# Causal self-attention, cross-attention, feed-forward and top-two mixture of experts

A Trainium2 kernel in raw Bass, and a series of changes to it. Each change is traced through the code, then its result is given.

The kernel takes 16 row tiles of 128 rows through self-attention, cross-attention, a feed-forward block and a routed expert stage; fp32 operands are split into fp16 high and low parts, and each product of split operands is three matmuls. In the self-attention loop PE forms scores in `ps[0]` to `ps[3]`, VectorE takes maxima and sums, ScalarE applies the exponential, and PE transposes the probabilities through `psT` and multiplies by the values into `psO`. The `l0_` steps normalise four blocks of four tiles and transpose them through `ps[2]` and `ps[3]` into `yT`, starting ahead of that loop and interleaved with its first iterations. Weights pass through a two-slot `stage` buffer: the sync engine loads a piece, ScalarE writes its high part and VectorE its low part. Each engine has its own program, and named semaphores with explicit counts are the only order between engines.

## The inputs

The reference program's inputs, by name, type and shape:

~~~text
x: float32 [1, 2048, 256]
ctx_1024: float32 [1, 1601, 256]
L0_xattn_w1: float32 [256, 1024]
L0_xattn_b1: float32 [1024]
L0_xattn_w2: float32 [1024, 256]
L0_xattn_b2: float32 [256]
L0_xattn_g1: float32 [256]
L0_xattn_beta1: float32 [256]
L0_xattn_g2: float32 [256]
L0_xattn_beta2: float32 [256]
L0_xattn_g3: float32 [256]
L0_xattn_beta3: float32 [256]
L0_ffn_wg: float32 [8, 256]
L0_ffn_w1: float32 [8, 512, 256]
L0_ffn_w3: float32 [8, 512, 256]
L0_ffn_w2: float32 [8, 256, 512]
~~~

## The kernel

This version passes the check below. Parts that the changes do not touch are left out, as marked.

~~~python
import numpy as np
import concourse.bass as bass
from concourse import mybir
from contextlib import ExitStack
F32, F16, U32, I32 = mybir.dt.float32, mybir.dt.float16, mybir.dt.uint32, mybir.dt.int32
ALU = mybir.AluOpType
ACT = mybir.ActivationFunctionType
X = mybir.AxisListType.X
P = 128
S, D = 2048, 256
L = 1601
DFF = 1024
NE, NI = 8, 512
TOP = 2
NT = S // P
KD = D // P
NZ = -(-L // P)
ZR = L - (NZ - 1) * P
KF = DFF // P
KI = NI // P
CH = 4 * P
TB = 4
NB = NT // TB
def full_tiles(blocks):
    return -(-(blocks * TB * TOP * P - NE * (P - 1)) // P)
PHASES = ((NB - 2, 0, full_tiles(NB - 2)),
          (NB - 1, full_tiles(NB - 2), full_tiles(NB - 1)),
          (NB, full_tiles(NB - 1), (TOP * S + NE * (P - 1)) // P))
EPS = 1e-5
WS = 64.0
SM = float(D) ** -0.5
MASKED = -60000.0
NP = KD * 2 + KI * D // CH
NJ = (TOP * S + NE * (P - 1)) // P
BL = NT
LISTS = (NE - 1) * BL + NJ
PW = 832
PARTS = ((0, 0), (0, 1), (1, 0))
def xattn_ffn_moe(nc, x, z, zT, w1, w2, wgT, we, b1, rows, out):
    with ExitStack() as ctx:
        def sb(name, shape, dt=F32):
            return ctx.enter_context(nc.sbuf_tensor(name, shape, dt))
        def sem(name):
            return ctx.enter_context(nc.semaphore(name))
        hrow = nc.dram_tensor("hrow", (S + P, 2 * D), F16, kind="Internal").ap()
        lists = nc.dram_tensor("lists", (LISTS * P, 2), U32, kind="Internal").ap()
# ... lines 47 to 67 left out
        NA = NE * NP * 2 * CH
# ... lines 69 to 97 left out
        qT = sb("qT", [P, 2, 2, KD, P], F16)
        zero = qT[:].rearrange("p q a k c -> p (q a k c)")[:, :2 * D]
        u = sb("u", [P, 2, D])
        nrm = sb("nrm", [P, 2, D])
# ... lines 102 to 120 left out
        slotf = sb("slotf", [P, TOP, TB])
        slots = sb("slots", [P, TOP, NT], U32)
        recs = sb("recs", [P, NT, TOP, 2], U32)
        ntile = sb("ntile", [P, NE])
        icum = sb("icum", [P, NE])
# ... lines 126 to 129 left out
        def inside(buf, at, shape, dt=F32):
            n = int(np.prod(shape[1:]))
            v = buf[:].rearrange("p a b -> p (a b)")[:, at:at + n].bitcast(dt)
            names = " ".join("abc"[:len(shape) - 1])
            return v.rearrange(f"p ({names}) -> p {names}", **{k: d for k, d in zip("abc", shape[1:])})
        fill = inside(qst, 0, [P, LISTS, 2], U32)
        lg = inside(u, 0, [P, TB, NE])
        top = inside(u, 32, [P, TB, 8])
        topi = inside(u, 64, [P, TB, 8], U32)
        oh = inside(u, 96, [P, TOP, TB, NE])
        slot = inside(u, 160, [P, TB, NE])
# ... lines 141 to 145 left out
        tabf = inside(qst, 0, [P, 2, NJ])
        tab = inside(qst, 2 * NJ, [P, 2, NJ], U32)
        rec = inside(qst, 4 * NJ, [P, NJ, 2], U32)
        ps = [ctx.enter_context(nc.psum_tensor(f"ps{n}", [P, CH], F32)) for n in range(8)]
        psT = ps[4:6]
        psO = ps[6:8]
        names = """vec_in b1_in x_in0 x_in1 x_in2 x_in3 consts fill_made stage_in0 stage_in1 st_hi st_lo
            l0_stat l0_agg l0_var l0_rstd l0_nrm l0_vhi l0_vlo l0_tr l0_hi l0_lo
            s_scores s_cmax s_nmax s_bias s_exp s_tr s_hi s_lo s_pv s_rsum s_rinv s_u s_stat s_agg s_var
            s_rstd s_nrm s_gam s_y
# ... lines 156 to 164 left out
        def wide(n, a=None):
            return (lambda q: stage[:, q, :n]) if a is None else \
                   (lambda q: stage[:, q, :n].rearrange("p (a n) -> p a n", a=a))
        pieces = []
        for t in range(0, NZ - 1, 2):
            pieces.append((z[t * P:(t + 2) * P, :].rearrange("(a p) d -> p a d", p=P), wide(2 * D, 2),
                           zs[:, 0, t:t + 2, :], zs[:, 1, t:t + 2, :], 1.0))
        pieces.append((z[(NZ - 1) * P:L, :], lambda q: stage[:ZR, q, :D], zs[:ZR, 0, NZ - 1, :],
                       zs[:ZR, 1, NZ - 1, :], 1.0))
        for k in range(KD):
            for a, b in ((0, L // 2), (L // 2, L)):
                pieces.append((zT[k * P:(k + 1) * P, a:b], wide(b - a), zTs[:, 0, k, a:b], zTs[:, 1, k, a:b], 1.0))
        for k in range(KD):
            for a in range(0, DFF, CH):
                pieces.append((w1[k * P:(k + 1) * P, a:a + CH], wide(CH), w1s[:, 0, k, a:a + CH],
                               w1s[:, 1, k, a:a + CH], WS))
        for k in range(0, KF, 2):
            pieces.append((w2[k * P:(k + 2) * P, :].rearrange("(a p) d -> p a d", p=P), wide(2 * D, 2),
                           w2s[:, 0, k:k + 2, :], w2s[:, 1, k:k + 2, :], WS))
        pieces.append((wgT.rearrange("(k p) e -> p k e", p=P), wide(KD * NE, KD), wgs[:, 0], wgs[:, 1], WS))
        def expert_piece(n):
            return (we[n, :, :] if isinstance(n, int) else we[bass.ds(n, 1), :, :].rearrange("a p c -> p (a c)"),
                    wide(CH), ew[:, n, 0, :], ew[:, n, 1, :], WS)
        N_SELF = 2 * NT - 4
        first = 2 * NP
        for n in range(first, first + N_SELF - len(pieces)):
            pieces.append(expert_piece(n))
        second = n + 1
        assert first >= FREE0
        LAST = 2 * NP - 1
        assert second - 1 + NT - 1 < FREE1
        rest = list(range(second + NT - 1, NE * NP))
        def wait(eng, name, n):
            eng.wait_ge(sm[name], n)
        def split_load(sp, piece, g, q):
            sp.wait_ge(sm["st_lo"], g - 1) if not (isinstance(g, int) and g < 2) else None
            sp.dma_start(piece[1](q), piece[0]).then_inc(sm[f"stage_in{q}"], 16)
        def split_hi(act_, piece, g, q):
            act_.wait_ge(sm[f"stage_in{q}"], 8 * (g - q) + 16)
            nc.scalar.activation(piece[2], piece[1](q), ACT.Copy, scale=piece[4]).then_inc(sm["st_hi"], 1)
        def split_lo(dve, piece, g, q):
            dve.wait_ge(sm["st_hi"], g + 1)
            nc.vector.scalar_tensor_tensor(piece[3], piece[1](q), piece[4], piece[2], ALU.mult,
                                           ALU.subtract).then_inc(sm["st_lo"], 1)
        def split_cross(fn, eng, s):
            if isinstance(s, int) and s > LAST:
                g = N_SELF + LAST + s
                fn(eng, expert_piece(s + (second - 1)), g, g % 2)
                return
            if isinstance(s, int) and s == 0:
                fn(eng, expert_piece(0), N_SELF, 0)
                return
            fn(eng, expert_piece(s), 2 * s + (N_SELF - 1), 1)
            fn(eng, expert_piece(s + (second - 1)), 2 * s + N_SELF, 0)
        G_FF = N_SELF + LAST + NT
        per = -(-len(rest) // NB)
        def split_ff(fn, eng, j, some=None):
            for m, n in enumerate(rest[j * per:(j + 1) * per]):
                g = G_FF + j * per + m
                if some is None or m in some:
                    fn(eng, expert_piece(n), g, g % 2)
        def bridge_dve():
            nc.vector.memset(bridge[:, 0:1], 0.0)
        def bridge_pool(col):
            nc.gpsimd.tensor_tensor(bridge[:, col:col + 1], expo[:, 0:1], expo[:, 0:1], ALU.mult)
        def chunk_of(i):
            return -(-(i + 1) // 4)
        EARLY = 4
        S_CH = [0]
        for i in range(NT):
            S_CH.append(S_CH[-1] + chunk_of(i))
        C_CH = -(-L // CH)
        CW = [CH] * (C_CH - 1) + [L - CH * (C_CH - 1)]
        L0_STATS = {0: 2, 2: 3}
        L0_NORM = {1: 2, 3: 3}
        L0_TRANS = {0: 1, 2: 2, 4: 3}
        L0_VLO = {1: 1, 3: 2, 5: 3}
        SPLITS = [0, 0] + [2] * (NT - 2)
        RANKS2_AT, H_AT, LOGITS_AT, RANKS_AT = 2, 4, 6, 8
        E_LOOP = RANKS_AT + 2
        LOOP = (2, NT - 4)
        def psY(j):
            return psT if j else ps[2:4]
        block = ctx.enter_context(nc.Block())
        def store_x1(sp, j):
            wait(sp, "n_x1", j + 1)
            sp.dma_start(out[j * TB * P:(j + 1) * TB * P, :].rearrange("(m p) d -> p m d", p=P),
                         y[:, j * TB:(j + 1) * TB, :]).then_inc(sm["x1_out"], 16)
        def store_h(sp, j):
            wait(sp, "m_hlo", j + 1)
            sp.dma_start(hrow[j * TB * P:(j + 1) * TB * P, :].rearrange("(m p) c -> p m c", p=P),
                         hs.rearrange("p m a d -> p m (a d)")).then_inc(sm["h_out"], 16)
        @block.sync
        def _(sp):
            def load_x(b, name):
                sp.dma_start(xin[:, b % 2], x[b * TB * P:(b + 1) * TB * P, :].rearrange("(m p) d -> p m d", p=P)
                             ).then_inc(sm[name + str(b % 2)], 16)
            for b in range(NB):
                sp.dma_start(y[:, b * TB:(b + 1) * TB, :],
                             x[b * TB * P:(b + 1) * TB * P, :].rearrange("(m p) d -> p m d", p=P)
                             ).then_inc(sm[f"x_in{b}"], 16)
            split_load(sp, pieces[0], 0, 0)
            split_load(sp, pieces[1], 1, 1)
            sp.dma_start(vec[:].rearrange("p a d -> p (a d)"), rows[:5 * D].partition_broadcast(P)).then_inc(sm["vec_in"], 16)
            sp.dma_start(b1c[:], b1).then_inc(sm["b1_in"], 16)
            wait(sp, "fill_made", 3)
            sp.dma_start(lists.rearrange("(p r) c -> p (r c)", p=P), fill.rearrange("p r c -> p (r c)")
                         ).then_inc(sm["fill_out"], 16)
            sp.dma_start(hrow[S:S + P, :], zero).then_inc(sm["fill_out"], 16)
            sp.dma_start(out[S:S + P, :], zero.bitcast(F32)).then_inc(sm["fill_out"], 16)
            for g in range(2, N_SELF):
                split_load(sp, pieces[g], g, g % 2)
            split_cross(split_load, sp, 0)
            split_cross(split_load, sp, 1)
            wait(sp, "s_y", NT)
            sp.dma_start(vec[:, 0:2, :].rearrange("p a d -> p (a d)"), rows[5 * D:].partition_broadcast(P)
                         ).then_inc(sm["vec_in"], 16)
# ... lines 282 to 288 left out
            def load_rec(n, q):
                at = sp.value_load(tab[0:1, 1, bass.ds(n, 1)], min_val=0, max_val=LISTS - 1)
                sp.dma_start(rec[:, n, :], lists[bass.ds(at * P, P), :]).then_inc(sm[f"rec_in{q}"], 16)
# ... lines 292 to 321 left out
        def _(pool):
            g = nc.gpsimd
            inc = lambda r: r.then_inc(sm["consts"], 1)
            inc(g.memset(ident[:], 0.0))
            inc(g.memset(ident16[:], 0.0))
# ... lines 327 to 329 left out
            inc(g.memset(tri[:], 1.0))
            wait(pool, "consts", 6)
            for t in (ident, ident16):
                inc(g.affine_select(out=t[:], in_=t[:], compare_op=ALU.not_equal, fill=1.0, base=0,
                                    pattern=[[-1, P]], channel_multiplier=1))
            inc(g.affine_select(out=mask[:], in_=mask[:], compare_op=ALU.is_ge, fill=MASKED, base=0,
                                pattern=[[-1, P]], channel_multiplier=1))
            def l0_rstd(b):
                wait(pool, "l0_var", b + 1)
                g.tensor_tensor(rstd4[:], veps4[:], expo[:], ALU.pow).then_inc(sm["l0_rstd"], 1)
            def l0_vlo(b):
                wait(pool, "l0_vhi", b + 1)
                g.tensor_tensor(yv[:, 1, b * TB:(b + 1) * TB, :], y[:, b * TB:(b + 1) * TB, :],
                                yv[:, 0, b * TB:(b + 1) * TB, :], ALU.subtract).then_inc(sm["l0_vlo"], 1)
# ... lines 344 to 346 left out
            iota = lambda o, pat, base=0, mult=0: inc(g.iota(o, pattern=pat, base=base, channel_multiplier=mult,
                                                             allow_small_or_imprecise_dtypes=True))
            inc(g.affine_select(out=tri[:], in_=tri[:], compare_op=ALU.is_gt, fill=0.0, base=0,
                                pattern=[[1, P]], channel_multiplier=-1))
            iota(iota8[:], [[1, NE]])
# ... lines 352 to 355 left out
            iota(recs[:].rearrange("p t c w -> p t (c w)"), [[P, NT], [0, 2 * TOP]], 0, 1)
            iota(fill, [[1, LISTS], [0, 2]], 0, LISTS)
            inc(g.memset(tri8[:], 1.0))
            wait(pool, "consts", 18)
            inc(g.affine_select(out=tri8[:], in_=tri8[:], compare_op=ALU.is_ge, fill=0.0, base=0,
                                pattern=[[1, NE], [-1, NE]], channel_multiplier=0))
            def ln_rstd(pre, i, q):
                pool.wait_ge(sm[pre + "var"], i + 1)
                g.tensor_tensor(rstd[:, q, :], veps[:, q, :], expo[:, 0:1], ALU.pow).then_inc(sm[pre + "rstd"], 1)
# ... lines 365 to 378 left out
            for i in range(1, NT):
                if i - 1 in L0_STATS:
                    l0_rstd(L0_STATS[i - 1])
                ln_rstd("s_", i - 1, (i - 1) % 2)
                ln_affine("s_", i - 1, (i - 1) % 2, 0)
                if i in L0_VLO:
                    l0_vlo(L0_VLO[i])
                if i == NT - 3:
                    wait(pool, "fill_out", 48)
# ... lines 388 to 393 left out
            def c_step(i, q):
                if not isinstance(i, int) or i + 3 < NT:
                    q_stage(i + 3, 1 - q)
                ln_rstd("c_", i, q)
                ln_affine("c_", i, q, 2)
# ... lines 399 to 406 left out
            def bc(row, n=TB):
                return vec[:, row, :].unsqueeze(1).broadcast_to([P, n, D])
            def blk(j):
                return y[:, j * TB:(j + 1) * TB, :]
            def x_beta(j):
                wait(pool, f"x2_in{j % 2}", 16 * (j // 2 + 1))
                g.tensor_tensor(xin[:, j % 2], xin[:, j % 2], bc(1), ALU.add).then_inc(sm["f_xb"], 1)
            def y_b2(j):
                wait(pool, "f_ytr", j + 1)
                g.tensor_tensor(blk(j), blk(j), bc(4), ALU.add).then_inc(sm["n_yb"], 1)
            def rstd_of(pre, j):
                wait(pool, pre + "var", j + 1)
                g.tensor_tensor(rstd4[:], veps4[:], expo[:], ALU.pow).then_inc(sm[pre + "rstd"], 1)
# ... lines 420 to 442 left out
            def phase_of(n):
                return [p for p, (_, n0, n1) in enumerate(PHASES) if n0 <= n < n1][0]
            def rows_of(p):
                return PHASES[p][0] * TB * P if p < 2 else S + P
# ... lines 447 to 462 left out
            def recs_loaded(p):
                for q in range(4):
                    wait(pool, f"rec_in{q}", 16 * ((PHASES[p][2] - q + 3) // 4))
# ... lines 466 to 470 left out
            for n in range(NJ):
                if n + 3 < NJ:
                    gather(n + 3)
                if n:
                    add(n - 1)
                for j, at in ((NB - 2, RANKS2_AT), (NB - 1, RANKS_AT)):
                    if n == at - 1:
                        recs_loaded(j - (NB - 2))
                    if at - 1 <= n < at - 1 + TB:
                        scatter(j, (n - (at - 1),))
            add(NJ - 1)
        @block.scalar
        def _(act_):
            a = nc.scalar
            def copy(o, i):
                return a.activation(o, i, ACT.Copy)
            def l0_his(b):
                for k in range(KD):
                    wait(act_, "l0_tr", KD * b + k + 1)
                    copy(yT[:, 0, k, b * TB:(b + 1) * TB, :],
                         ps[2 + k][:].rearrange("p (m t) -> p m t", m=TB)).then_inc(sm["l0_hi"], 1)
                copy(yv[:, 0, b * TB:(b + 1) * TB, :], y[:, b * TB:(b + 1) * TB, :]).then_inc(sm["l0_vhi"], 1)
            def exps(pre, q, count, c, w):
                act_.wait_ge(sm[pre + "bias"], count)
                a.activation(prob[:, q, c * CH:c * CH + w], ps[c][:, :w], ACT.Exp, bias=nbias[:, q, :], scale=SM,
                             accum_out=esum[:, q, c:c + 1]).then_inc(sm[pre + "exp"], 1)
            def q_hi(t, q, k):
                act_.wait_ge(sm["c_qtr"], t + 1)
                copy(qT[:, q, 0, :, :], psT[k][:, P:P + D].rearrange("p (k t) -> p k t", k=KD)).then_inc(sm["c_qhi"], 1)
            def c_exps(t, q, c):
                exps("c_", q, t + 1, c, CW[c])
            grp = [0]
            def s_his(i, g):
                n = min(4, i + 1 - 4 * g)
                grp[0] += 1
                wait(act_, "s_tr", grp[0])
                copy(probT[:, i % 2, 0, 4 * g:4 * g + n, :],
                     psT[(grp[0] - 1) % 2][:, :n * P].rearrange("p (k t) -> p k t", k=n)).then_inc(sm["s_hi"], 1)
            def s_exps(i, c):
                exps("s_", i % 2, i + 1, c, min(CH, (i + 1) * P - c * CH))
            l0_his(0)
            s_exps(0, 0)
            for i in range(NT):
                ng = chunk_of(i)
                nch = chunk_of(i + 1) if i + 1 < NT else 0
                for g in range(min(3, ng)):
                    s_his(i, g)
                for n in range(sum(SPLITS[:i]), sum(SPLITS[:i + 1])):
                    split_hi(act_, pieces[n], n, n % 2)
                for c in range(nch):
                    s_exps(i + 1, c)
                    if c == 1 and ng > 3:
                        s_his(i, 3)
                if i == NT - 1:
                    for c in range(C_CH):
                        c_exps(0, 0, c)
                        if c == 1:
                            s_his(i, 3)
                if i in L0_TRANS:
                    l0_his(L0_TRANS[i])
                if i == NT - 2:
                    wait(act_, "fill_out", 48)
                    q_hi(0, 0, 0)
                    q_hi(1, 1, 1)
            def c_his(i, q, g, nxt2=False):
                act_.wait_ge(sm["c_tr"], 4 * i + g + 1)
                if nxt2:
                    act_.wait_ge(sm["c_qtr"], i + 3)
                n = 4 if g < 3 else 1
                r = P if g < 3 else ZR
                copy(probT[:r, q, 0, 4 * g:4 * g + n, :],
                     psT[g % 2][:r, :n * P].rearrange("p (k t) -> p k t", k=n)).then_inc(sm["c_hi"], 1)
            def c_step(i, q, nxt=True, nxt2=True):
                c_his(i, q, 0)
                c_his(i, q, 1)
                c_his(i, q, 2)
                if nxt:
                    for c in range(C_CH):
                        c_exps(i + 1, 1 - q, c)
                c_his(i, q, 3, nxt2)
                if nxt2:
                    q_hi(i + 2, q, 1)
                split_cross(split_hi, act_, i)
            for i in range(LOOP[0]):
                c_step(i, i % 2)
            with act_.Fori(LOOP[0], LOOP[1] - 1, 2) as i:
                c_step(i, 0)
                c_step(i + 1, 1)
            for i in range(LOOP[1], NT - 1):
                c_step(i, i % 2, i + 1 < NT, i + 2 < NT)
            def y_hi(j):
                wait(act_, "f_ytr", j + 1)
                for k in range(KD):
                    copy(ybT[:, 0, k, :], psY(j)[k][:]).then_inc(sm["f_yhi"], 1)
            def relu(j, f):
                n = j * KF + f
                wait(act_, "f_up", n + 1)
                a.activation(hidT[:, 0, f, :], ps[f % 2][:], ACT.Relu, bias=b1c[:, f:f + 1], scale=1.0 / WS)
                if n >= 4:
                    wait(act_, "f_lo", n - 3)
                a.activation(hid[:, f % 4, :], ps[f % 2][:], ACT.Relu, bias=b1c[:, f:f + 1],
                             scale=1.0 / WS).then_inc(sm["f_hi"], 1)
            def h_hi(j):
                wait(act_, "m_h", TB * (j + 1))
                if j:
                    wait(act_, "h_out", 16 * j)
                copy(hs[:, :, 0, :], h4).then_inc(sm["m_hhi"], 1)
            def h_copy(j):
                wait(act_, "h_tr", j + 1)
                for n in range(2):
                    copy(hT[:, 2 * n:2 * n + 2].rearrange("p m a k c -> p (m a k c)"),
                         ps[2 + n][:].bitcast(F16)).then_inc(sm["h_cp"], 1)
            def gates(j):
                wait(act_, "r_dl", j + 1)
                a.activation(ex[:], dl[:], ACT.Exp).then_inc(sm["r_exp"], 1)
            wait(act_, "b1_in", 16)
            i = NT - 1
            c_his(i, i % 2, 0)
# ... lines 589 to 591 left out
            c_his(i, i % 2, 3)
            split_cross(split_hi, act_, i)
            for f in range(EARLY):
                relu(0, f)
            for j in range(NB):
# ... lines 597 to 600 left out
                if j + 1 < NB:
                    y_hi(j + 1)
                split_ff(split_hi, act_, j, (0, 1))
                if j:
                    h_hi(j - 1)
                split_ff(split_hi, act_, j, (2, 3))
                if j:
                    h_copy(j - 1)
            def x_copy(n, q):
                act_.wait_ge(sm["e_xtr"], n + 1)
                copy(xT[:, q, :, :].rearrange("p b c -> p (b c)"), psO[q][:, D:].bitcast(F16)).then_inc(sm["e_xcp"], 1)
            def silu(n, q):
                act_.wait_ge(sm["e_up"], n + 1)
                a.activation(sil[:, q, :], ps[2 * q][:], ACT.Silu, scale=1.0 / WS).then_inc(sm["e_sil"], 1)
            def act_hi(n, q):
                act_.wait_ge(sm["e_tr"], n + 1)
                copy(actT[:, q, 0, :, :].rearrange("p k t -> p (k t)"), psT[q][:]).then_inc(sm["e_ahi"], 1)
            def e_step(n, q, nxt=True):
                silu(n, q)
                act_hi(n - 1, 1 - q)
                if nxt:
                    x_copy(n + 1, 1 - q)
# ... lines 623 to 626 left out
            for n in range(1, E_LOOP):
# ... lines 628 to 634 left out
                if n == LOGITS_AT:
                    gates(NB - 1)
            with act_.Fori(E_LOOP, NJ - 2, 2) as n:
                e_step(n, 0)
                e_step(n + 1, 1)
            e_step(NJ - 1, 0, False)
            act_hi(NJ - 1, 0)
        @block.tensor
        def _(pe):
            t = nc.tensor
            def mm3(o, lhs, rhs, first, last):
                for n, (a, b) in enumerate(PARTS):
                    r = t.matmul(o, lhs(a), rhs(b), start=first and n == 0, stop=last and n == 2)
                return r
            def l0_trans(b):
                if b:
                    wait(pe, "l0_lo", KD * b)
                for m in range(TB):
                    wait(pe, "l0_nrm", TB * b + m + 1)
                    for k in range(KD):
                        r = t.transpose(ps[2 + k][:, m * P:(m + 1) * P], y[:, b * TB + m, k * P:(k + 1) * P], ident[:])
                        if m == TB - 1:
                            r.then_inc(sm["l0_tr"], 1)
            wait(pe, "consts", 9)
            l0_trans(0)
            def q_trans(i, q, k):
                pe.wait_ge(sm["c_qst"], i + 1)
                for m in range(KD):
                    r = t.transpose(psT[k][:, (m + 1) * P:(m + 2) * P], qst[:, q, m * P:(m + 1) * P], ident[:])
                r.then_inc(sm["c_qtr"], 1)
            def c_scores(i, q, cs, first=False):
                if 0 in cs:
                    pe.wait_ge(sm["c_qlo"], i + 1)
                for c in cs:
                    if not first:
                        pe.wait_ge(sm["c_exp"], 4 * i + (c - 3))
                    w = CW[c]
                    for k in range(KD):
                        r = mm3(ps[c][:, :w], lambda a: qT[:, q, a, k, :],
                                lambda b: zTs[:, b, k, c * CH:c * CH + w], k == 0, k == KD - 1)
                    r.then_inc(sm["c_scores"], 1)
            grp = [0]
            def s_scores(i, cs):
                n = chunk_of(i)
                wait(pe, "l0_lo", KD * (NB if n > 2 else i // TB + 1))
                for c in cs:
                    w = min(CH, (i + 1) * P - c * CH)
                    prev = [j for j in range(i) if chunk_of(j) > c]
                    if prev:
                        wait(pe, "s_exp", S_CH[prev[-1]] + c + 1)
                    o = ps[c][:, :w]
                    diag = c == n - 1
                    for k in range(KD):
                        r = mm3(o, lambda a: yT[:, a, k, i, :],
                                lambda b: yT[:, b, k, 4 * c:4 * c + w // P, :],
                                k == 0, k == KD - 1 and not diag)
                    if diag:
                        r = t.matmul(ps[c][:, w - P:w], ident16[:], mask[:], start=False, stop=True)
                    r.then_inc(sm["s_scores"], 1)
            def s_trans(i, g):
                grp[0] += 1
                k = grp[0] - 1
                if k >= 2:
                    wait(pe, "s_lo", k - 1)
                if i == NT - 1 and g == 0:
                    wait(pe, "c_qlo", 2)
                wait(pe, "s_exp", S_CH[i] + g + 1)
                n = min(4, i + 1 - 4 * g)
                for m in range(n):
                    r = t.transpose(psT[k % 2][:, m * P:(m + 1) * P],
                                    prob[:, i % 2, (4 * g + m) * P:(4 * g + m + 1) * P], ident[:])
                r.then_inc(sm["s_tr"], 1)
            def s_pv(i, g):
                wait(pe, "s_lo", S_CH[i] + g + 1)
                if g == 0:
                    wait(pe, "l0_vlo", i // TB + 1)
                    if i >= 2:
                        wait(pe, "s_u", i - 1)
                for m in range(4 * g, min(4 * g + 4, i + 1)):
                    r = mm3(psO[i % 2][:, :D], lambda a: probT[:, i % 2, a, m, :], lambda b: yv[:, b, m, :],
                            m == 0, m == i)
                if 4 * g + 4 >= i + 1:
                    r.then_inc(sm["s_pv"], 1)
            s_scores(0, (0,))
            for i in range(NT):
# ... lines 720 to 734 left out
                for g in range(ng):
                    s_pv(i, g)
                    if g == 0 and ng > 3:
                        s_trans(i, 3)
                if i in L0_TRANS:
                    l0_trans(L0_TRANS[i])
                if i == NT - 2:
                    wait(pe, "s_lo", grp[0])
# ... lines 743 to 845 left out
            def ranks(j):
                wait(pe, "consts", 19)
                wait(pe, "r_cho", j + 1)
                for m in range(TB):
# ... lines 850 to 855 left out
            def counts(p):
                tiles = PHASES[p][0] * TB
                for n in range(tiles):
                    r = t.matmul(ps[2][:, CH - NE:], ones[:], cho[:, n, :], start=n == 0, stop=n == tiles - 1)
                r.then_inc(sm["r_count"], 1)
# ... lines 861 to 944 left out
            def routed(j):
                ranks(j)
                counts(j - (NB - 3))
            def routing_read(j):
                wait(pe, "r_rk", j + 1)
                wait(pe, "r_used", j - (NB - 3) + 1)
# ... lines 951 to 964 left out
        def _(dve):
            v = nc.vector
            links = [0]
            def link(ins):
                links[0] += 1
                ins.then_inc(sm["chain"], 1)
                dve.wait_ge(sm["chain"], links[0])
            def normalise(pre, src, q, i):
                dve.wait_ge(sm[pre + "rstd"], i + 1)
                v.tensor_scalar(nrm[:, q, :], src, mv[:, q, 0:1], rstd[:, q, :], ALU.subtract,
                                ALU.mult).then_inc(sm[pre + "nrm"], 1)
            def aggregate4(pre, b):
                for m in range(TB):
                    v.bn_aggr(mv4[:, m, :], stat4[:, m, :]).then_inc(sm[pre + "agg"], 1)
                wait(dve, pre + "agg", TB * (b + 1))
                v.tensor_scalar(veps4[:], mv4[:, :, 1], EPS, None, ALU.add).then_inc(sm[pre + "var"], 1)
            def normalise4(pre, src, dst, b, done):
                wait(dve, pre + "rstd", b + 1)
                for m in range(TB):
                    v.tensor_scalar(dst(m), src(m), mv4[:, m, 0:1], rstd4[:, m:m + 1], ALU.subtract,
                                    ALU.mult).then_inc(sm[done], 1)
            def l0_stats(b, parts=(0, 1)):
                if 0 in parts:
                    wait(dve, f"x_in{b}", 16)
                    for m in range(TB):
                        v.bn_stats(stat4[:, m, :], y[:, b * TB + m, :]).then_inc(sm["l0_stat"], 1)
                if 1 in parts:
                    wait(dve, "l0_stat", TB * (b + 1))
                    if b:
                        wait(dve, "l0_nrm", TB * b)
                    aggregate4("l0_", b)
            def l0_norm(b):
                tile = lambda m: y[:, b * TB + m, :]
                normalise4("l0_", tile, tile, b, "l0_nrm")
            def l0_los(b):
                for k in range(KD):
                    wait(dve, "l0_hi", KD * b + k + 1)
                    v.tensor_tensor(yT[:, 1, k, b * TB:(b + 1) * TB, :],
                                    ps[2 + k][:].rearrange("p (m t) -> p m t", m=TB),
                                    yT[:, 0, k, b * TB:(b + 1) * TB, :], ALU.subtract).then_inc(sm["l0_lo"], 1)
            l0_stats(0)
            l0_stats(1, (0,))
# ... lines 1007 to 1009 left out
            def maxes(pre, q, c, w, scores):
                dve.wait_ge(sm[pre + "scores"], scores)
                v.tensor_reduce(cmax[:, q, c:c + 1], ps[c][:, :w], X, ALU.max).then_inc(sm[pre + "cmax"], 1)
            def bias(pre, q, n, i, count):
                dve.wait_ge(sm[pre + "cmax"], count)
                v.tensor_reduce(nmax[:, q, :], cmax[:, q, :n], X, ALU.max, negate=True).then_inc(sm[pre + "nmax"], 1)
                dve.wait_ge(sm[pre + "nmax"], i + 1)
                v.tensor_scalar(nbias[:, q, :], nmax[:, q, :], SM, None, ALU.mult).then_inc(sm[pre + "bias"], 1)
            def sums(pre, q, n, i, count):
                dve.wait_ge(sm[pre + "exp"], count)
                v.tensor_reduce(rsum[:, q, :], esum[:, q, :n], X, ALU.add).then_inc(sm[pre + "rsum"], 1)
                dve.wait_ge(sm[pre + "rsum"], i + 1)
                v.reciprocal(rinv[:, q, :], rsum[:, q, :]).then_inc(sm[pre + "rinv"], 1)
            def residual(pre, i, q):
                dve.wait_ge(sm[pre + "rinv"], i + 1)
                dve.wait_ge(sm[pre + "pv"], i + 1)
                v.scalar_tensor_tensor(u[:, q, :], psO[q][:, :D], rinv[:, q, :], y[:, i, :], ALU.mult,
                                       ALU.add).then_inc(sm[pre + "u"], 1)
            def row_stats(pre, i, q):
                dve.wait_ge(sm[pre + "u"], i + 1)
                v.bn_stats(stat[:, q, :], u[:, q, :]).then_inc(sm[pre + "stat"], 1)
            def row_aggr(pre, i, q):
                dve.wait_ge(sm[pre + "stat"], i + 1)
                if not isinstance(i, int):
                    bridge_dve()
                v.bn_aggr(mv[:, q, :], stat[:, q, :]).then_inc(sm[pre + "agg"], 1)
            def row_var(pre, i, q):
                dve.wait_ge(sm[pre + "agg"], i + 1)
                v.tensor_scalar(veps[:, q, :], mv[:, q, 1:2], EPS, None, ALU.add).then_inc(sm[pre + "var"], 1)
            ROWS = (residual, row_stats, row_aggr, row_var)
            def between(ones_, others):
                for n in range(max(len(ones_), len(others))):
                    for part in (ones_, others):
                        if n < len(part):
                            part[n]()
            def q_lo(t, q, k):
                dve.wait_ge(sm["c_qhi"], t + 1)
                v.tensor_tensor(qT[:, q, 1, :, :], psT[k][:, P:P + D].rearrange("p (k t) -> p k t", k=KD),
                                qT[:, q, 0, :, :], ALU.subtract).then_inc(sm["c_qlo"], 1)
            def c_max(i, q, c):
                maxes("c_", q, c, CW[c], 4 * i + c + 1)
            def c_bias(i, q):
                bias("c_", q, C_CH, i, 4 * i + 4)
            grp = [0]
            def s_los(i, g):
                n = min(4, i + 1 - 4 * g)
                grp[0] += 1
                wait(dve, "s_hi", grp[0])
                k = (grp[0] - 1) % 2
                v.tensor_tensor(probT[:, i % 2, 1, 4 * g:4 * g + n, :],
                                psT[k][:, :n * P].rearrange("p (k t) -> p k t", k=n),
                                probT[:, i % 2, 0, 4 * g:4 * g + n, :], ALU.subtract).then_inc(sm["s_lo"], 1)
            def s_max(i, c):
                maxes("s_", i % 2, c, min(CH, (i + 1) * P - c * CH), S_CH[i] + c + 1)
            def s_bias(i):
                bias("s_", i % 2, chunk_of(i), i, S_CH[i + 1])
            def s_norm(i):
                if i >= 2:
                    wait(dve, "s_y", i - 1)
                normalise("s_", u[:, i % 2, :], i % 2, i)
            s_max(0, 0)
            s_bias(0)
            l0_norm(1)
            def empty_records():
                v.memset(zero.bitcast(U32), 0).then_inc(sm["fill_made"], 1)
                wait(dve, "consts", 19)
                v.memset(fill[:, :, 1], 0).then_inc(sm["fill_made"], 1)
                v.tensor_scalar(fill[:, :, 0], fill[:, :, 0], P - 1, S, ALU.bitwise_and,
                                ALU.bitwise_or).then_inc(sm["fill_made"], 1)
            def later(f, *args):
                return lambda: f(*args)
            for i in range(NT):
                ng = chunk_of(i)
                nch = chunk_of(i + 1) if i + 1 < NT else 0
                for g in range(min(2, ng)):
                    s_los(i, g)
                maxs = [later(s_max, i + 1, c) for c in range(nch)]
                if ng > 2:
                    maxs.insert(2, later(s_los, i, 2))
                if nch:
                    maxs.append(later(s_bias, i + 1))
                if i == NT - 1:
                    maxs = [later(c_max, 0, 0, c) for c in range(C_CH)]
                    maxs.insert(2, later(s_los, i, 2))
                    maxs.append(later(c_bias, 0, 0))
                between(maxs, [later(f, "s_", i - 1, (i - 1) % 2) for f in ROWS] if i else [])
                sums("s_", i % 2, ng, i, S_CH[i + 1])
                if i:
                    s_norm(i - 1)
                if ng > 3:
                    s_los(i, 3)
                if i == 0:
                    empty_records()
                if i in L0_STATS:
                    l0_stats(L0_STATS[i])
                if i in L0_NORM:
                    l0_norm(L0_NORM[i])
                for n in range(sum(SPLITS[:i]), sum(SPLITS[:i + 1])):
                    split_lo(dve, pieces[n], n, n % 2)
                if i - 1 in L0_TRANS:
                    l0_los(L0_TRANS[i - 1])
                if i == NT - 2:
                    q_lo(0, 0, 0)
                    q_lo(1, 1, 1)
            def c_los(i, q, g, nxt2=False):
                n = 4 if g < 3 else 1
                r = P if g < 3 else ZR
                dve.wait_ge(sm["c_hi"], 4 * i + g + 1)
                if nxt2:
                    dve.wait_ge(sm["c_qhi"], i + 3)
                v.tensor_tensor(probT[:r, q, 1, 4 * g:4 * g + n, :],
                                psT[g % 2][:r, :n * P].rearrange("p (k t) -> p k t", k=n),
                                probT[:r, q, 0, 4 * g:4 * g + n, :], ALU.subtract).then_inc(sm["c_lo"], 1)
            def c_norm(i, q):
                if isinstance(i, int) and i < 2:
                    wait(dve, "s_y", NT - 1 + i)
                else:
                    dve.wait_ge(sm["c_y"], i - 1)
                normalise("c_", u[:, q, :], q, i)
            def c_step(i, q, nxt=True, nxt2=True):
                c_los(i, q, 0)
                c_los(i, q, 1)
                before = ("s_", NT - 1) if isinstance(i, int) and i == 0 else ("c_", i - 1)
                maxs = [later(c_max, i + 1, 1 - q, c) for c in range(C_CH)] if nxt else []
                maxs.insert(2, later(c_los, i, q, 2))
                if nxt:
                    maxs.append(later(c_bias, i + 1, 1 - q))
                between(maxs, [later(f, *before, 1 - q) for f in ROWS])
                sums("c_", q, C_CH, i, 4 * i + 4)
                if isinstance(i, int) and i == 0:
                    s_norm(NT - 1)
                else:
                    c_norm(i - 1, 1 - q)
# ... lines 1143 to 1153 left out
            def y_lo(j):
                for k in range(KD):
                    wait(dve, "f_yhi", KD * j + k + 1)
                    v.tensor_tensor(ybT[:, 1, k, :], psY(j)[k][:], ybT[:, 0, k, :], ALU.subtract).then_inc(sm["f_ylo"], 1)
            def hid_lo(j, f):
                wait(dve, "f_hi", KF * j + f + 1)
                v.tensor_tensor(hidT[:, 1, f, :], hid[:, f % 4, :], hidT[:, 0, f, :],
                                ALU.subtract).then_inc(sm["f_lo"], 1)
# ... lines 1162 to 1169 left out
            def out_moments(j):
                wait(dve, "n_stat", TB * (j + 1))
                aggregate4("n_", j)
# ... lines 1173 to 1185 left out
            def x1_stats(j):
                wait(dve, "n_x1", j + 1)
                for m in range(TB):
                    v.bn_stats(stat4[:, m, :], y[:, j * TB + m, :]).then_inc(sm["m_stat"], 1)
            def x1_aggr(j):
                wait(dve, "m_stat", TB * (j + 1))
                aggregate4("m_", j)
            def h_norm(j):
                normalise4("m_", lambda m: y[:, j * TB + m, :], lambda m: h4[:, m, :], j, "m_h")
            def h_lo(j):
                wait(dve, "m_hhi", j + 1)
                v.tensor_tensor(hs[:, :, 1, :], h4, hs[:, :, 0, :], ALU.subtract).then_inc(sm["m_hlo"], 1)
# ... lines 1198 to 1322 left out
            def gated(n, q):
                dve.wait_ge(sm["e_sil"], n + 1)
                v.scalar_tensor_tensor(act[:, q, :], ps[2 * q + 1][:], 1.0 / WS, sil[:, q, :], ALU.mult,
                                       ALU.mult).then_inc(sm["e_act"], 1)
            def act_lo(n, q):
                dve.wait_ge(sm["e_ahi"], n + 1)
                v.tensor_tensor(actT[:, q, 1, :, :].rearrange("p k t -> p (k t)"), psT[q][:],
                                actT[:, q, 0, :, :].rearrange("p k t -> p (k t)"), ALU.subtract).then_inc(sm["e_alo"], 1)
# ... lines 1331 to 1336 left out
            def e_step(n, q):
                gated(n, q)
                act_lo(n - 1, 1 - q)
                weighted(n - 2, q)
# ... lines 1341 to 1373 left out
def kernel(**inputs):
# ... lines 1375 to 1395 left out
    args = [nc.dram_tensor(k, v.shape, mybir.dt.from_np(v.dtype), kind="ExternalInput").ap()
            for k, v in arrays.items()]
    out = nc.dram_tensor("out", (S + P, D), F32, kind="ExternalOutput").ap()
# ... lines 1399 to 1402 left out
~~~

## The check

Each version is built for the chip and then run in the instruction-level simulator with its race detector on. The run must end, and the outputs must be finite and agree with the reference within bounds. A version can fail by a data race (a PSUM bank conflict among them), a semaphore race, a deadlock, NaN or inf, wrong values, a read of memory that it has not written, or a refusal by the build. The simulator fills memory that was never written with NaN and refuses most reads of bytes that still belong to an earlier tile.

## Change 1, to the kernel above

~~~diff
--- before.py
+++ after.py
@@ -235,10 +235,10 @@
             S_CH.append(S_CH[-1] + chunk_of(i))
         C_CH = -(-L // CH)
         CW = [CH] * (C_CH - 1) + [L - CH * (C_CH - 1)]
-        L0_STATS = {0: 2, 2: 3}
-        L0_NORM = {1: 2, 3: 3}
-        L0_TRANS = {0: 1, 2: 2, 4: 3}
-        L0_VLO = {1: 1, 3: 2, 5: 3}
+        L0_STATS = {1: 2, 3: 3}
+        L0_NORM = {2: 2, 4: 3}
+        L0_TRANS = {0: 1, 3: 2, 5: 3}
+        L0_VLO = {1: 1, 4: 2, 6: 3}
         SPLITS = [0, 0] + [2] * (NT - 2)
         RANKS2_AT, H_AT, LOGITS_AT, RANKS_AT = 2, 4, 6, 8
         E_LOOP = RANKS_AT + 2
@@ -508,6 +508,9 @@
                      psT[(grp[0] - 1) % 2][:, :n * P].rearrange("p (k t) -> p k t", k=n)).then_inc(sm["s_hi"], 1)
             def s_exps(i, c):
                 exps("s_", i % 2, i + 1, c, min(CH, (i + 1) * P - c * CH))
+            def s_splits(i):
+                for n in range(sum(SPLITS[:i]), sum(SPLITS[:i + 1])):
+                    split_hi(act_, pieces[n], n, n % 2)
             l0_his(0)
             s_exps(0, 0)
             for i in range(NT):
@@ -515,12 +518,14 @@
                 nch = chunk_of(i + 1) if i + 1 < NT else 0
                 for g in range(min(3, ng)):
                     s_his(i, g)
-                for n in range(sum(SPLITS[:i]), sum(SPLITS[:i + 1])):
-                    split_hi(act_, pieces[n], n, n % 2)
+                if i >= NT // 2:
+                    s_splits(i)
                 for c in range(nch):
                     s_exps(i + 1, c)
                     if c == 1 and ng > 3:
                         s_his(i, 3)
+                if i < NT // 2:
+                    s_splits(i)
                 if i == NT - 1:
                     for c in range(C_CH):
                         c_exps(0, 0, c)
@@ -676,7 +681,7 @@
             grp = [0]
             def s_scores(i, cs):
                 n = chunk_of(i)
-                wait(pe, "l0_lo", KD * (NB if n > 2 else i // TB + 1))
+                wait(pe, "l0_lo", KD * (i // TB + 1))
                 for c in cs:
                     w = min(CH, (i + 1) * P - c * CH)
                     prev = [j for j in range(i) if chunk_of(j) > c]
~~~

The change shifts the `l0_` steps of blocks 2 and 3 one iteration later, moves ScalarE's `split_hi` calls after `s_exps` for iterations below `NT // 2`, and makes `s_scores` wait on `l0_lo` only through row tile `i`'s block. Two things are to be checked: whether `l0_los(3)` finishes reading `ps[2]` and `ps[3]` before `s_scores` overwrites them, and whether the `stage_in`, `st_hi` and `st_lo` waits can all complete.

With `L0_TRANS = {0: 1, 3: 2, 5: 3}` VectorE runs `l0_los(3)` at the end of iteration 6, behind `s_bias(7)`, `sums` and two `split_lo` calls; its reads of `ps[2]` and `ps[3]` bring `l0_lo` to 7 and 8. Row 8 is the first with `chunk_of` 3, and its chunk 2 is the first score written to `ps[2]`. Its wait is now KD * (8 // 4 + 1) = 6, met by `l0_los(2)` in iteration 4, and `prev` is empty for c = 2. PE's waits on `s_exp` 11 and 12 reach back only to `s_bias(7)`; `s_pv(7, 0)`, which asks for `s_lo` 11, comes after row 8's scores.

ScalarE now runs `s_exps(7, c)` before `s_splits(6)`, so PE can write `ps[2]` while VectorE still waits for `st_hi` 9 and 10. `l0_los(3)` then reads a bank that PE is writing or has overwritten.

The split waits do complete: pieces 8 and 9 load at `st_lo` 7 and 8, given in iteration 5, and `s_splits(6)` needs nothing later. The unordered pair on `ps[2]` remains a race.

Verdict: it fails with a data race.

Result: the version failed with a data race.

~~~text
PsumBankConflict: PSUM bank conflict (core 0): DVE READ(ps2) and the earlier PE WRITE(ps2) both use PSUM bank 2, partitions 0-31, and nothing orders them: the earlier instruction is PE instruction #245 and engine DVE is only synchronized with PE instructions through #203. Two engines may not access one 2048-byte PSUM bank within the same 32-partition quadrant at the same time, reads included and whether or not their bytes overlap (here partitions 0-127 on PE and 0-127 on DVE): the bank is one single-ported RAM per partition and the hardware does not arbitrate. On trn2 the NEFF runs to completion and NRT reports TRAINIUM_NC_ERROR_TYPE_PSUM_COLLISION (NRT_EXEC_COMPLETED_WITH_ERR, code 1004), a colliding read can return corrupted data and a colliding Activation or DVE write is mostly dropped; measured for every pairing of a PE write, an Activation read or write and a DVE read or write in one block, clean across quadrants and across banks. Order the two with a semaphore wait, or put them on different banks. (neuron-cc's scheduler fences such pairs, in a pass concourse does not run; Tile serializes the accesses to each PSUM bank.)
[cut]
~~~

## Change 2, to the kernel above

~~~diff
--- before.py
+++ after.py
@@ -235,10 +235,10 @@
             S_CH.append(S_CH[-1] + chunk_of(i))
         C_CH = -(-L // CH)
         CW = [CH] * (C_CH - 1) + [L - CH * (C_CH - 1)]
-        L0_STATS = {0: 2, 2: 3}
-        L0_NORM = {1: 2, 3: 3}
-        L0_TRANS = {0: 1, 2: 2, 4: 3}
-        L0_VLO = {1: 1, 3: 2, 5: 3}
+        L0_STATS = {1: 2, 3: 3}
+        L0_NORM = {2: 2, 4: 3}
+        L0_TRANS = {0: 1, 3: 2, 5: 3}
+        L0_VLO = {1: 1, 4: 2, 6: 3}
         SPLITS = [0, 0] + [2] * (NT - 2)
         RANKS2_AT, H_AT, LOGITS_AT, RANKS_AT = 2, 4, 6, 8
         E_LOOP = RANKS_AT + 2
@@ -1070,12 +1070,11 @@
             s_max(0, 0)
             s_bias(0)
             l0_norm(1)
-            def empty_records():
-                v.memset(zero.bitcast(U32), 0).then_inc(sm["fill_made"], 1)
-                wait(dve, "consts", 19)
-                v.memset(fill[:, :, 1], 0).then_inc(sm["fill_made"], 1)
-                v.tensor_scalar(fill[:, :, 0], fill[:, :, 0], P - 1, S, ALU.bitwise_and,
-                                ALU.bitwise_or).then_inc(sm["fill_made"], 1)
+            v.memset(zero.bitcast(U32), 0).then_inc(sm["fill_made"], 1)
+            wait(dve, "consts", 19)
+            v.memset(fill[:, :, 1], 0).then_inc(sm["fill_made"], 1)
+            v.tensor_scalar(fill[:, :, 0], fill[:, :, 0], P - 1, S, ALU.bitwise_and,
+                            ALU.bitwise_or).then_inc(sm["fill_made"], 1)
             def later(f, *args):
                 return lambda: f(*args)
             for i in range(NT):
@@ -1098,8 +1097,6 @@
                     s_norm(i - 1)
                 if ng > 3:
                     s_los(i, 3)
-                if i == 0:
-                    empty_records()
                 if i in L0_STATS:
                     l0_stats(L0_STATS[i])
                 if i in L0_NORM:
~~~

The change shifts the `l0_` steps of blocks 2 and 3 one iteration later and runs the body of `empty_records` on VectorE before the loop instead of in iteration 0. Two things are to be checked: whether Pool reaches `consts` 19 without needing VectorE work queued behind that wait, and whether `l0_stats`, `l0_rstd` and `l0_norm` still take `stat4`, `mv4` and `rstd4` in block order.

Pool's nineteenth `consts` increment is the `affine_select` on `tri8`, right after `wait(pool, "consts", 18)` and ahead of its loop over `i`. `l0_rstd(2)` and `ln_rstd("s_", ...)`, which need VectorE's loop, stand in that loop. `l0_rstd` of blocks 0 and 1 asks for `l0_var` 1 and 2; `l0_norm(1)`, which waits for `l0_rstd` 2, precedes the moved wait, so VectorE gives both first. `l0_vlo(0)` asks for `l0_vhi` 1, which follows PE's `l0_trans(0)` and block 0's normalisation. No needed VectorE work is behind the wait, so it ends.

`l0_stats(2)` now runs in iteration 1 and waits `l0_nrm` 8 before `aggregate4` rewrites `mv4`, so `l0_norm(1)` has finished with `mv4` and `rstd4`. Pool's `l0_rstd(2)` at i = 2 waits `l0_var` 3, and `l0_norm(2)` in iteration 2 waits `l0_rstd` 3. `l0_stats(3)` in iteration 3 waits `l0_nrm` 12, `l0_rstd(3)` at i = 4 waits `l0_var` 4, and `l0_norm(3)` in iteration 4 waits `l0_rstd` 4. `aggregate4` waits for its own `l0_agg` counts, so `stat4` has been read before the next block's `bn_stats`. Each buffer passes from block to block in order. Row 8 still waits for `l0_lo` KD * NB = 8, given by `l0_los(3)` in iteration 6, before it writes `ps[2]`.

Verdict: it passes the check.

Result: the version passed the check.

## Change 3, to the kernel above

~~~diff
--- before.py
+++ after.py
@@ -508,6 +508,9 @@
                      psT[(grp[0] - 1) % 2][:, :n * P].rearrange("p (k t) -> p k t", k=n)).then_inc(sm["s_hi"], 1)
             def s_exps(i, c):
                 exps("s_", i % 2, i + 1, c, min(CH, (i + 1) * P - c * CH))
+            def s_splits(i):
+                for n in range(sum(SPLITS[:i]), sum(SPLITS[:i + 1])):
+                    split_hi(act_, pieces[n], n, n % 2)
             l0_his(0)
             s_exps(0, 0)
             for i in range(NT):
@@ -515,12 +518,14 @@
                 nch = chunk_of(i + 1) if i + 1 < NT else 0
                 for g in range(min(3, ng)):
                     s_his(i, g)
-                for n in range(sum(SPLITS[:i]), sum(SPLITS[:i + 1])):
-                    split_hi(act_, pieces[n], n, n % 2)
+                if i >= NT // 2:
+                    s_splits(i)
                 for c in range(nch):
                     s_exps(i + 1, c)
                     if c == 1 and ng > 3:
                         s_his(i, 3)
+                if i < NT // 2:
+                    s_splits(i)
                 if i == NT - 1:
                     for c in range(C_CH):
                         c_exps(0, 0, c)
~~~

The change puts ScalarE's `split_hi` loop into `s_splits` and calls it after the `s_exps` loop for iterations below `NT // 2`, before it otherwise. Two things are to be checked: whether each `s_exps` can get its `s_bias` without VectorE first needing an `st_hi` queued behind it, and whether pieces still pass through `stage` once each and in order, as the `stage_in` and `st_hi` counts assume.

VectorE's iteration i places `s_max(i + 1, c)` and `s_bias(i + 1)` before its own `split_lo` calls. The last `st_hi` counts it must have passed by then belong to pieces of iteration i - 1, and ScalarE issues `s_splits(i - 1)` before it enters iteration i. So for i = 5, `s_exps(6, c)` waits `s_bias` 7 behind `split_lo` of pieces up to 5 only, while `s_splits(5)` with pieces 6 and 7 follows the exponentials. `sums` in iteration 5 asks for `s_exp` 8, row 5's exponentials, issued in ScalarE's iteration 4. No `st_hi` that VectorE needs first is queued behind the waiting `s_exps`.

`i >= NT // 2` and `i < NT // 2` exclude each other, so each i calls `s_splits` once. `SPLITS` sums to 2 * 14 = 28 = N_SELF, with pieces 2 * (i - 2) and the next one in iteration i. At the switch, `s_splits(7)` gives 10 and 11, and `s_splits(8)` then gives 12 and 13. Piece 12 waits `stage_in0` at 8 * 12 + 16 = 112, seven loads of 16, and `split_load` holds it for `st_lo` 11. Counts and slots match the order.

Verdict: it passes the check.

Result: the version passed the check.

## Change 4, on top of change 2

~~~diff
--- before.py
+++ after.py
@@ -508,6 +508,9 @@
                      psT[(grp[0] - 1) % 2][:, :n * P].rearrange("p (k t) -> p k t", k=n)).then_inc(sm["s_hi"], 1)
             def s_exps(i, c):
                 exps("s_", i % 2, i + 1, c, min(CH, (i + 1) * P - c * CH))
+            def s_splits(i):
+                for n in range(sum(SPLITS[:i]), sum(SPLITS[:i + 1])):
+                    split_hi(act_, pieces[n], n, n % 2)
             l0_his(0)
             s_exps(0, 0)
             for i in range(NT):
@@ -515,12 +518,14 @@
                 nch = chunk_of(i + 1) if i + 1 < NT else 0
                 for g in range(min(3, ng)):
                     s_his(i, g)
-                for n in range(sum(SPLITS[:i]), sum(SPLITS[:i + 1])):
-                    split_hi(act_, pieces[n], n, n % 2)
+                if i >= NT // 2:
+                    s_splits(i)
                 for c in range(nch):
                     s_exps(i + 1, c)
                     if c == 1 and ng > 3:
                         s_his(i, 3)
+                if i < NT // 2:
+                    s_splits(i)
                 if i == NT - 1:
                     for c in range(C_CH):
                         c_exps(0, 0, c)
~~~

The change calls ScalarE's `split_hi` loop, now `s_splits`, after the `s_exps` loop for iterations below `NT // 2` and before it otherwise, with the `L0_` tables unchanged. Two things are to be checked: whether `l0_his`, now behind `s_exps` and `s_splits` together, can still meet every wait that `l0_los` and `l0_vlo` place on it, and whether `st_hi` and `st_lo` still count the same pieces.

`l0_his` closes ScalarE's iterations 0, 3 and 5. In iteration 3 it stands behind `s_exps(4, c)`, which need `s_bias` 5 from VectorE's iteration 3, and behind `s_splits(3)`, whose pieces 2 and 3 load at `st_lo` 1 and 2 from iteration 2. Its own `l0_tr` 6 comes from `l0_trans(2)`, which waits `l0_lo` 4 from iteration 1 and `l0_nrm` 12 from iteration 2. `l0_los(2)` asks for `l0_hi` 6 only in iteration 4, and Pool's `l0_vlo(2)` asks for `l0_vhi` 3 at i = 4.

In iteration 5 the same call needs `s_bias` 7 from VectorE's iteration 5, `st_lo` 5 and 6 from iteration 4, and `l0_trans(3)` with `l0_lo` 6 and `l0_nrm` 16, both from iteration 4. `l0_los(3)` and `l0_vlo(3)` wait in iteration 6, so all those waits are met. Row 8 still waits for `l0_lo` 8 before writing `ps[2]`.

Exactly one of the two conditions calls `s_splits(i)`, with the bounds VectorE uses for `split_lo`. The 28 pieces keep ascending order, so `st_hi` n + 1 and `st_lo` g - 1 name the same pieces as before.

Verdict: it passes the check.

Result: the version passed the check.
